# A change to a kernel

A Trainium2 kernel in raw Bass. Each change is traced through the code before it is run; then its result is given, and at the end why.

## The kernel

This version passes the check below. Parts that the changes do not touch are left out, as marked.

~~~python
from contextlib import ExitStack
import concourse.bass as bass
from concourse import mybir
P = 128
F = 128
HEADS, HD = 4, 32
J = 8
GE = J * P
U = 4
V = 8
C = 4
PN = 128
# ... lines 13 to 16 left out
B = 32
# ... lines 18 to 30 left out
def gnn_kernel(nc, x, src, dst, edge_attr, W, a, W_weight, b_weight, W_gate, b_gate, out):
    N, E = x.shape[0], src.shape[0]
    G = -(-E // (GE * U)) * U
    PAD = N + P
    PAD_SRC = -(-N // P) * P
    FULL, REST = E // GE, E % GE
    CH = [(k, min(P, G - k)) for k in range(0, G, P)]
    PADDED = [k for k, (g0, n) in enumerate(CH) if g0 + n > FULL]
    T = -(-N // NT)
    PN_LAST = (N - (T - 1) * NT) // C
    WINDOWS = -(-N // P)
    GU, GV = G // U, G // V
    GC = G + U
    TAIL = (G + 1) * GE - E
    KH = 2 * G + 4
    ZERO = -(-N // GU // 2) * 2
    assert N * F % (10 * P) == 0 and N % 10 == 0 and N <= ZERO * GU <= N + P and ZERO <= 2 * P and (N - (T - 1) * NT) % C == 0 and T % XU == 1 and T // XU >= 2
    assert G % V == 0 and GV >= 2 and FULL >= G - U and len(CH) == 2
    assert PAD_SRC < N + P and PAD_SRC < B * B * NODES_IN_BUCKET and (G + 1) * GE <= 2 * MIDDLE and TAIL % 4 == 0 and TAIL // 4 <= 4 * P and TAIL // 4 % 4 and U == 4
    with ExitStack() as ctx:
# ... lines 51 to 58 left out
        table0 = dram("table0", [N + P, TW])
        score_dst = dram("score_dst", [N + P, 3 * HEADS], BF16)
        x1 = dram("x1", [N + P, F])
        late = dram("late", [N + P, F])
        later = dram("later", [N + P, F])
        latest = dram("latest", [N + P, F])
        table_a = dram("table_a", [N + P, 2 * F])
        table_b = dram("table_b", [N + P, 2 * F])
        parts = dram("parts", [(G + 1) * GE, YW])
# ... lines 68 to 105 left out
        win_i = sb("win_i", [P, G + 1], I32)
# ... lines 107 to 136 left out
        nodes_w = sb("nodes_w", [P, U, 2 * F])
        ea = sb("ea", [P, U, J * F])
        gat = sb("gat", [P, U, J * TW])
        rows = sb("rows", [P, U, J, YW])
# ... lines 141 to 149 left out
        to_edge = sb("to_edge", [P, 2, GE])
        to_node = sb("to_node", [P, 2, GE])
        msg = sb("msg", [P, 2, GE])
# ... lines 153 to 164 left out
        to_edge_b = to_edge[:, 0, :].bitcast(BF16)[:, 0:GE]
# ... lines 166 to 170 left out
        sig = ea[:, 0:2, :].rearrange("p r (j f) -> p r j f", j=J)
# ... lines 172 to 179 left out
        ids = t0[:].rearrange("p s c f -> p (s c f)")[:, 0:2 * GE].bitcast(I32).rearrange("p (c e) -> p c e", c=2)
        rel_rows = tail[:].rearrange("p c f -> p (c f)")[:, 0:GE].bitcast(BF16).rearrange("p (c e) -> p c e", c=2)
        def prep_int(k):
            return rows[:, k].rearrange("p j f -> p (j f)")[:, 0:2 * GE].bitcast(I32).rearrange(
                "p (s e) -> p s e", s=2)
        def prep_real(k, s):
            return ea[:, 2 * k + s, :]
        diag = to_edge[:, 0, 0:4 * P].rearrange("p (c n) -> p c n", c=4)
        same = to_edge[:, 1, 0:2 * P].rearrange("p (h n) -> p h n", h=2)
        iota_u = msg[:, 1, 0:B * J]
        masked = msg[:, 1, B * J:3 * B * J].rearrange("p (h b u) -> p h b u", h=2, b=B)
        prep_low = to_node[:].rearrange("p a b -> p (a b)")[:, 0:G * J].bitcast(I32)
        prep_tmp = msg[:, 0, :]
        consts, weights, w_ps, w_sb = sem("consts"), sem("weights"), sem("w_ps"), sem("w_sb")
        edges_in = sem("edges_in")
        prep_dve, prep_diag, prep_ps = sem("prep_dve"), sem("prep_diag"), sem("prep_ps")
        real_up, turned, idx_up = sem("real_up"), sem("turned"), sem("idx_up")
        hist_hot, hist_ps, hist_up, total_ps = sem("hist_hot"), sem("hist_ps"), sem("hist_up"), sem("total_ps")
        first_up, first_ps = sem("first_up"), sem("first_ps")
        counted_up, counted_ps = sem("counted_up"), sem("counted_ps")
        windows_known = sem("windows_known")
        tails = sem("tails")
        x_in = sems("x_in", XU)
        x_copied, t_stored = sem("x_copied"), sems("t_stored", XU)
        node_dve, node_var, node_std, node_xn = sem("node_dve"), sem("node_var"), sem("node_std"), sem("node_xn")
        node_rstd, node_scales, node_xd = sem("node_rstd"), sem("node_scales"), sem("node_xd")
        node_tp, node_ht, node_ps, half_up = sem("node_tp"), sem("node_ht"), sem("node_ps"), sem("half_up")
        node_out, scores_dve, scores_up = sem("node_out"), sem("scores_dve"), sem("scores_up")
        a_first, a_second, b_first, b_second = sem("a_first"), sem("a_second"), sem("b_first"), sem("b_second")
        nodes_done = sem("nodes_done")
        past_waits = sem("past_waits")
        pass_dve = sems("pass_dve", 3)
        pass_go, pass_done = sems("pass_go", 3), sems("pass_done", 3)
        rel_up, ids_in = sems("rel_up", 2), sem("ids_in")
        spread_up, to_edge_up = sems("spread_up", 2), sems("to_edge_up", 2)
        slot_up, msgs0, expanded = sem("slot_up"), sem("msgs0"), sem("expanded")
        gathered, sdw_in = sems("gathered", V), sems("sdw_in", U)
        dve0, to_node0 = sem("dve0"), sem("to_node0")
        acc_up, copied0 = sem("acc_up"), sem("copied0")
        x1_in, x1_st = sem("x1_in"), sem("x1_st")
        hot_up, turned_ps, turned_sb = sem("hot_up"), sem("turned_ps"), sem("turned_sb")
        counts_ps = sem("counts_ps")
        run_dve, digits_up = sem("run_dve"), sem("digits_up")
        equal_ps, earlier_up, places_ps, picked_up, pos_up = (
            sem("equal_ps"), sem("earlier_up"), sem("places_ps"), sem("picked_up"), sem("pos_up"))
        ea_in, bw_in = sems("ea_in", U), sems("bw_in", U)
        ea_tp, ea_t, z1_up, part_up = sem("ea_tp"), sem("ea_t"), sem("z1_up"), sem("part_up")
        dve1, sidx_up = sem("dve1"), sem("sidx_up")
        placed = sems("placed", U)
        all_placed = sem("all_placed")
        rows_in, aw_in = sems("rows_in", U), sems("aw_in", U)
        back_up, near_up, to_node2, to_edge_ps, to_edge2 = sem("back_up"), sem("near_up"), sem("to_node2"), sem("to_edge_ps"), sem("to_edge2")
        z2_up, pre_up, acts, m_up = sem("z2_up"), sem("pre_up"), sem("acts"), sem("m_up")
        sum_up, copied2 = sem("sum_up"), sem("copied2")
        zeroed, added, sums_added = sem("zeroed"), sems("added", 4), sem("sums_added")
        both_in, out_st, both_added = sems("both_in", 6), sems("out_st", 6), sem("both_added")
        late_added = sem("late_added")
        N_PADS, N_CONST = 1 + 2 * len(PADDED), 29 + 2 * len(PADDED)
        N_WEIGHT = 16 * (1 + 2 * HEADS + 6 + 2)
        def used(t):
            return PN_LAST if isinstance(t, int) and t == T - 1 else PN
        def node_rows(table, t):
            return table[bass.ds(t * NT, used(t) * C), :].rearrange("(p c) f -> p (c f)", c=C)
        LAST, LC = 10, N * F // P // 10
        flat_rows = rows[:].rearrange("p s j f -> p (s j f)")
        flat_ea = ea[:].rearrange("p s f -> p (s f)")
        def last_rows(table, k):
            return table[k * (N // LAST):(k + 1) * (N // LAST), :].rearrange("r f -> (r f)").rearrange("(p e) -> p e", p=P)
        def sums_a(k):
            return flat_rows[:, k % 6 * LC:(k % 6 + 1) * LC]
        def sums_b(k):
            return (flat_ea if k % 2 else flat_gat)[:, k % 6 // 2 * LC:(k % 6 // 2 + 1) * LC]
        def sums_c(k):
            at = (to_node, to_edge, msg, xt, t0, hot)[k % 6]
            at = at[:].rearrange({3: "p a b -> p (a b)", 4: "p a b c -> p (a b c)"}[len(at.shape)])
            return (at.bitcast(F32) if k % 6 == 5 else at)[:, 0:LC]
        def sums_d(k):
            at = (srcf, dstf, src_i, pos, key, xn)[k % 6]
            at = at[:].rearrange({3: "p a b -> p (a b)", 4: "p a b c -> p (a b c)"}[len(at.shape)])
            return (at.bitcast(F32) if k % 6 in (2, 4) else at)[:, 0:LC]
        def turned_near(s):
# ... lines 261 to 266 stand in the diff
            sp.wait_ge(consts, N_PADS)
            for k, (g0, n) in enumerate(CH):
                full = max(0, min(n, FULL - g0))
                for s, arr in enumerate((src, dst)):
                    even = full // 16 * 16
                    sp.dma_start(prep_int(k)[0:even, s, :], arr[g0 * GE:(g0 + even) * GE].rearrange(
                        "(g e) -> g e", e=GE)).then_inc(edges_in, 16)
                    if even < full:
                        sp.dma_start(prep_int(k)[even:full, s, :], arr[(g0 + even) * GE:(g0 + full) * GE].rearrange(
                            "(g e) -> g e", e=GE)).then_inc(edges_in, 16)
                    else:
                        sp.sem_inc(edges_in, 16)
                    if REST and g0 <= FULL < g0 + n:
                        sp.dma_start(prep_int(k)[full:full + 1, s, 0:REST],
                                     arr[FULL * GE:E].rearrange("(g e) -> g e", g=1)).then_inc(edges_in, 16)
                    else:
                        sp.sem_inc(edges_in, 16)
            def load_nodes(layer, t, i, s):
                sp.wait_ge(node_xd, layer * T + t + 1)
                sp.wait_ge(node_xn, layer * T + t + 1)
                sp.dma_start(xt[0:used(t), s].rearrange("p c f -> p (c f)"),
                             node_rows(x1 if layer else x, t)).then_inc(x_in[s], 16)
            def nodes(layer):
                with sp.Fori(0, T // XU) as i:
                    for s in range(XU):
                        load_nodes(layer, XU * i + s, i, s)
                load_nodes(layer, T - 1, T // XU, 0)
                if layer == 0:
                    for k in range(LAST):
                        sp.dma_start(last_rows(x1, k), last_rows(x, k)).then_inc(x_copied, 16)
                sp.wait_ge(nodes_done, layer + 1)
            def window_start(g):
                return sp.value_load(win_i[0:1, bass.ds(g, 1)], min_val=0, max_val=N)
            nodes(0)
            for at, n, rows_of, e in ((0, FULL // 2, 2, 0), (FULL // 2, FULL % 2, 1, 0), (FULL // 2, 1, FULL % 2, REST)):
                first = at * 2 * GE + (FULL % 2 * GE if e else 0)
                if e:
                    sp.dma_start(ids[at:at + 1, FULL % 2, 0:e], dst[first:E].rearrange("(g e) -> g e", g=1)).then_inc(
                        ids_in, 16)
                elif n and rows_of:
                    sp.dma_start(ids[at:at + n, 0:rows_of, :], dst[first:first + n * rows_of * GE].rearrange(
                        "(p c e) -> p c e", c=rows_of, e=GE)).then_inc(ids_in, 16)
                else:
                    sp.sem_inc(ids_in, 16)
            passes = sp.value_load(passes_i[0:1, 0, 2:3], min_val=1, max_val=WINDOWS)
            with sp.Fori(0, passes) as w:
                sp.wait_ge(pass_go[0], w + 1)
                sp.sem_inc(past_waits, 1)
                with sp.Fori(0, GU) as i:
                    for table in (late, later, latest):
                        sp.dma_start(table[bass.ds(i * ZERO, ZERO), :].rearrange("(p c) f -> p (c f)", c=2),
                                     zeros[0:ZERO // 2, :]).then_inc(zeroed, 16)
                    for s in range(U):
                        sp.wait_ge(expanded, U * (w * GU + i) + s + 1)
                        sp.sem_inc(past_waits, 1)
                        first = window_start(U * i + s)
                        sp.dma_start(sdw[:, s, :], score_dst[bass.ds(first, P), :]).then_inc(sdw_in[s], 16)
# ... lines 324 to 372 stand in the diff
            sp.sem_inc(past_waits, 1)
            sp.wait_ge(all_placed, 1)
            def load_rows(g, s):
                sp.dma_start(rows[:, s].rearrange("p (a j) f -> p a (j f)", a=2), parts[bass.ds(g * GE, GE), :].rearrange(
                    "(a p j) f -> p a (j f)", a=2, j=J // 2)).then_inc(rows_in[s], 16)
            with sp.Fori(0, passes2) as w:
                sp.wait_ge(pass_go[2], w + 1)
                sp.sem_inc(past_waits, 1)
                with sp.Fori(0, GU) as i:
                    for s in range(U):
                        sp.wait_ge(pre_up, 2 * (U * (w * GU + i) + s + 1))
                        load_rows(U * i + s, s)
                        for side in range(2):
                            first = sp.value_load(win_src_i[0:1, bass.ds(2 * (U * i + s) + side, 1)], min_val=0, max_val=N)
                            sp.dma_start(nodes_w[side * H:(side + 1) * H, s, :], table_a[bass.ds(first, H), :]).then_inc(
                                aw_in[s], 16)
                sp.sem_inc(pass_done[2], 1)
            sp.wait_ge(pass_done[2], 2 * passes2 + 1)
            for k in range(LAST):
                if k >= 6:
                    sp.wait_ge(out_st[k % 6], 16 * (k // 6))
                sp.dma_start(sums_a(k), last_rows(x1, k)).then_inc(both_in[k % 6], 16)
                if k >= 5:
                    sp.wait_ge(both_added, k - 4)
                    sp.dma_start(last_rows(out, k - 5), sums_a(k - 5)).then_inc(out_st[(k - 5) % 6], 16)
            for k in range(LAST - 5, LAST):
                sp.wait_ge(both_added, k + 1)
                sp.dma_start(last_rows(out, k), sums_a(k)).then_inc(out_st[k % 6], 16)
            for k in range(6):
                sp.wait_ge(out_st[k], 16 * len(range(k, LAST, 6)))
        @block.gpsimd
        def _(pool):
            step = [0]
            def const(ins):
                step[0] += 1
                ins.then_inc(consts, 1)
                pool.wait_ge(consts, step[0])
            const(nc.gpsimd.memset(a_diag[:], 0.0))
            for k in PADDED:
                const(nc.gpsimd.memset(prep_int(k)[:, 0, :], PAD_SRC))
                const(nc.gpsimd.memset(prep_int(k)[:, 1, :], PAD))
            const(nc.gpsimd.memset(ones[:], 1.0))
            const(nc.gpsimd.memset(ones_b[:], 1.0))
            const(nc.gpsimd.memset(eps[:], EPS))
            const(nc.gpsimd.memset(less_three[:], -3.0))
            const(nc.gpsimd.iota(iota_n[:], [[1, P]], base=0, channel_multiplier=0,
                                 allow_small_or_imprecise_dtypes=True))
            const(nc.gpsimd.iota(iota_p[:], [[0, 1]], base=0, channel_multiplier=1,
                                 allow_small_or_imprecise_dtypes=True))
            const(nc.gpsimd.iota(place[:], [[GE // 2, KH]], base=0, channel_multiplier=0,
                                 allow_small_or_imprecise_dtypes=True))
            const(nc.gpsimd.iota(dump[:], [[P, J]], base=G * GE, channel_multiplier=1,
                                 allow_small_or_imprecise_dtypes=True))
            const(nc.gpsimd.iota(dump_k[:], [[P, J]], base=G * GE - MIDDLE, channel_multiplier=1,
                                 allow_small_or_imprecise_dtypes=True))
            const(nc.gpsimd.iota(iota_m[:], [[0, 4], [1, B]], base=0, channel_multiplier=0,
                                 allow_small_or_imprecise_dtypes=True))
            const(nc.gpsimd.iota(iota_u, [[0, B], [1, J]], base=0, channel_multiplier=0,
                                 allow_small_or_imprecise_dtypes=True))
            const(nc.gpsimd.affine_select(out=ident[:], in_=ones[:], pattern=[[-1, P]], compare_op=ALU.is_equal,
                                          fill=0.0, base=0, channel_multiplier=1))
            const(nc.gpsimd.affine_select(out=before_3[:], in_=ones[0:B, :].rearrange("p (r n) -> p r n", r=4),
                                          pattern=[[0, 4], [1, B]], compare_op=ALU.is_gt, fill=0.0, base=0,
                                          channel_multiplier=-1))
            const(nc.gpsimd.memset(before_b[:], 0.0))
            const(nc.gpsimd.affine_select(out=before_b[:], in_=before_b[:], pattern=[[0, 4], [1, P]],
                                          compare_op=ALU.is_gt, fill=FAR, base=0, channel_multiplier=-1))
            for d in range(2):
                const(nc.gpsimd.tensor_copy(iota_b[:, d], iota_n[:, 0:B].unsqueeze(2).to_broadcast([P, B, J])))
            const(nc.gpsimd.tensor_copy(ident_b[:], ident[:]))
            const(nc.gpsimd.memset(zeros[:], 0.0))
            for at, n, mask, less in ((0, B, LOW - 1, LOW // 2), (B, B, 0x3FFFF - (LOW - 1), MIDDLE), (2 * B, 2 * B, 0, 0)):
                const(nc.gpsimd.memset(masks[at:at + n, :], mask))
                const(nc.gpsimd.memset(middle[at:at + n, :], float(less)))
            const(nc.gpsimd.memset(tail[:], 0.0))
            const(nc.gpsimd.memset(tail[:, :, 2 * F:2 * F + 1], float(PAD_SRC)))
# ... lines 449 to 455 left out
            for s in range(XU):
                at = N + P // XU * s
                for table, empty, done in ((score_dst, zeros[:].bitcast(BF16)[0:P // XU, 0:3 * HEADS], t_stored),
                                           (table_b, zeros[0:P // XU, :], t_stored)):
                    pool.dma_start(table[at:at + P // XU, :], empty).then_inc(done[s], 16)
            pool.dma_start(table_a[N:N + P, :], zeros[:]).then_inc(tails, 16)
            pool.dma_start(x1[N:N + P, :], zeros[:, 0:F]).then_inc(tails, 16)
            pool.dma_start(table0[N:N + P, :], zeros[:, 0:TW]).then_inc(tails, 16)
            per = TAIL // 4
            whole = per // 4
            for k in range(4):
                at = E + k * per
                pool.dma_start(parts[at:at + 4 * whole, :].rearrange("(p c) f -> p c f", c=4),
                               tail[0:whole, :, :]).then_inc(placed[k], 16)
                pool.dma_start(parts[at + 4 * whole:at + per, :].rearrange("(p c) f -> p c f", p=1),
                               tail[0:1, 0:per % 4, :]).then_inc(placed[k], 16)
            def store_outs(layer, t, s):
                if layer == 0:
                    pool.wait_ge(scores_up, t + 1)
                    pool.sem_inc(past_waits, 1)
# ... lines 476 to 479 left out
                else:
                    pool.wait_ge(b_second, 2 * t + 4)
                    pool.sem_inc(past_waits, 1)
                    pool.dma_start(node_rows(table_b, t),
                                   ab[0:used(t), s, 1].rearrange("p c f -> p (c f)")).then_inc(t_stored[s], 16)
                    pool.wait_ge(a_second, 2 * t + 4)
                    pool.sem_inc(past_waits, 1)
                    pool.dma_start(node_rows(table_a, t),
                                   ab[0:used(t), s, 0].rearrange("p c f -> p (c f)")).then_inc(t_stored[s], 16)
            def nodes(layer):
                with pool.Fori(0, T // XU - 1) as i:
# ... lines 491 to 501 left out
            passes = pool.value_load(passes_i[0:1, 0, 2:3], min_val=1, max_val=WINDOWS)
            nc.gpsimd.memset(ids[FULL // 2 // 32 * 32:P], PAD).then_inc(nodes_done, 1)
            with pool.Fori(0, passes) as w:
                with pool.Fori(0, GV) as i:
                    for s in range(V):
                        pool.wait_ge(slot_up, w * G + V * i + s + 1)
                        pool.sem_inc(past_waits, 1)
                        for j in range(J):
                            nc.gpsimd.indirect_dma_start(
                                out=fetched(s)[:, j * TW:(j + 1) * TW], out_offset=None, in_=table0,
                                in_offset=bass.IndirectOffsetOnAxis(ap=sidx[:, s, j:j + 1], axis=0),
                            ).then_inc(gathered[s], 16)
            nodes(1)
            pool.sem_inc(nodes_done, 1)
            with pool.Fori(0, passes) as w:
                with pool.Fori(0, GU) as i:
                    turn = pool.snap(w * GU + i)
                    for s in range(U):
                        q = U * turn + s
                        pool.wait_ge(sidx_up, q + 1)
                        for j in range(J):
                            if j % 2 == 0:
                                pool.wait_ge(part_up, 4 * q + j // 2 + 5)
                                pool.sem_inc(past_waits, 1)
                            nc.gpsimd.indirect_dma_start(
                                out=parts, out_offset=bass.IndirectOffsetOnAxis(ap=sidx[:, s, j:j + 1], axis=0),
                                in_=rows[:, s, j, :], in_offset=None,
                                bounds_check=(G + 1) * GE - 1, oob_is_err=True,
                            ).then_inc(placed[s], 16)
            for s in range(U):
                pool.wait_ge(placed[s], 16 * J * GU * passes + 32)
            pool.sem_inc(all_placed, 1)
            passes2 = pool.value_load(passes_i[0:1, 1, 2:3], min_val=1, max_val=2 * WINDOWS)
            pool.wait_ge(zeroed, 48 * GU * passes)
            pool.sem_inc(past_waits, 1)
            for k, empty in enumerate((late[N:N + H, :], late[N + H:N + P, :], later[N:N + P, :], latest[N:N + P, :])):
                pool.dma_start(empty, zeros[0:empty.shape[0], 0:F]).then_inc(added[k], 16)
            with pool.Fori(0, passes2) as w:
                pool.wait_ge(pass_go[2], w + 1)
                pool.sem_inc(past_waits, 1)
                with pool.Fori(0, GV) as i:
                    turn = pool.snap(w * GV + i)
                    for s in range(V):
                        q = V * turn + s
                        first = [pool.value_load(win_src_i[0:1, bass.ds(2 * (V * i + s) + a, 1)], min_val=0, max_val=N)
                                 for a in range(2)]
                        pool.wait_ge(copied2, 2 * q + 4)
                        for a in range(2):
                            k = table_of[2 * s + a]
                            pool.wait_ge(added[k], 16 * (table_of.count(k) * turn + table_of[:2 * s + a].count(k)) + 16)
                            pool.sem_inc(past_waits, 1)
                            pool.dma_start((x1, late, later, latest)[k][bass.ds(first[a], H), :], sums[s][a * H:(a + 1) * H, :],
# ... lines 554 to 557 left out
                pool.sem_inc(pass_done[2], 1)
        @block.tensor
        def _(pe):
# ... lines 561 to 605 left out
            def nodes(layer):
# ... lines 607 to 612 left out
                with pe.Fori(0, T // XU - (1 - layer)) as i:
# ... lines 614 to 618 left out
            def spread_rel(phase, i, s):
                pick_row = ident_b[:, bass.ds(U // 2 * i + s // 2, 1)].to_broadcast([P, P])
                for h in range(2):
                    mmi = pe.matmul(spread[:, h, :], pick_row, rel_rows[:, s % 2, h * GE // 2:(h + 1) * GE // 2],
# ... lines 623 to 628 left out
            with pe.Fori(0, GU) as i:
# ... lines 630 to 648 left out
            passes = pe.value_load(passes_i[0:1, 0, 2:3], min_val=1, max_val=WINDOWS)
# ... lines 650 to 683 left out
            def by_dst_step(s, q, i, turn, w, first):
                if s > 0 or not first:
# ... lines 686 to 688 left out
                    if s > 1 or not first:
# ... lines 690 to 698 left out
                if s > 0 or not first:
                    match_keys((s - 1) % U, q - 1)
            with pe.Fori(0, passes) as w:
                pe.wait_ge(pass_go[0], w + 1)
                pe.sem_inc(past_waits, 1)
# ... lines 704 to 706 left out
                with pe.Fori(0, GU - 1) as i:
                    turn = pe.snap(w * GU + i + 1)
# ... lines 709 to 724 left out
            def turn_edges(s, q, turn):
                pe.wait_ge(ea_in[s], 32 * (turn + 1))
                for h in range(2):
                    pe.wait_ge(ea_t, 2 * q + h + 1)
                    for j in range(4 * h, 4 * h + 4):
                        mmi = pe.transpose(ps[:, 2 + h, (j % 4) * P:(j % 4 + 1) * P],
                                           ea[:, s, j * F:(j + 1) * F], ident[:])
                    mmi.then_inc(ea_tp, 1)
            def edge_products(s, q, f, i, turn):
                pe.wait_ge(to_edge_up[1], f + 1)
                spread_rel(1, i, s + 1)
                pe.wait_ge(bw_in[s], 16 * (turn + 1))
                pe.wait_ge(ea_t, 2 * q + 4)
                for k in range(4):
                    pe.wait_ge(part_up, 4 * q + k + 1)
                    for j in range(2 * k, 2 * k + 2):
# ... lines 741 to 743 left out
                        mmi = pe.matmul(z, to_edge[:, s % 2, j * P:(j + 1) * P], nodes_w[:, s, :],
                                        start=False, stop=True)
                    mmi.then_inc(z1_up, 1)
            with pe.Fori(0, passes) as w:
                pe.wait_ge(pass_go[1], w + 1)
                pe.sem_inc(past_waits, 1)
                spread_rel(1, 0, 0)
                turn_edges(0, w * G, w * GU)
                with pe.Fori(0, GU - 1) as i:
                    turn = pe.snap(w * GU + i)
# ... lines 754 to 757 left out
                turn = pe.snap(w * GU + GU - 1)
# ... lines 759 to 763 left out
            passes2 = pe.value_load(passes_i[0:1, 1, 2:3], min_val=1, max_val=2 * WINDOWS)
# ... lines 765 to 770 left out
            def add_sources(s, q, turn):
                pe.wait_ge(to_edge2, q + 1)
                pe.wait_ge(aw_in[s], 32 * (turn + 1))
                for u in range(J // 2):
                    if u % 2 == 0:
                        pe.wait_ge(pre_up, 2 * (U - 1) + 2 * q + u // 2 + 1)
                    for a in range(2):
                        mmi = pe.matmul(ps[:, 4 + u // 2 * 2 + a, (u % 2) * 2 * F:(u % 2 + 1) * 2 * F],
                                        to_edge[a * H:(a + 1) * H, s % 2, u * P:(u + 1) * P],
                                        nodes_w[a * H:(a + 1) * H, s, :], start=True, stop=True)
# ... lines 781 to 792 left out
            def by_src_step(s, q, turn, first):
                if s > 0 or not first:
                    add_sources((s - 1) % U, q - 1, turn if s > 0 else turn - 1)
                turn_over(s, q)
                if s >= 3 or not first:
                    sum_rows((s - 3) % U, q - 3)
            with pe.Fori(0, passes2) as w:
                for s in range(U):
                    by_src_step(s, w * G + s, w * GU, True)
                with pe.Fori(0, GU - 1) as i:
                    turn = pe.snap(w * GU + i + 1)
# ... lines 804 to 809 left out
        def _(act):
# ... lines 811 to 850 left out
            def turned_out(layer, t, s):
                act.wait_ge(node_tp, t + layer * T + 1)
                nc.scalar.activation(ht[:, s % 2], tp[:, 0:NT], ACT.Relu).then_inc(node_ht, 1)
            def outs(layer, t, i, s):
                act.wait_ge(t_stored[s], 32 * (i + slot_rounds(s, layer) + 1))
                if layer == 0:
                    act.wait_ge(node_ps, t + 1)
                    nc.scalar.activation(t0[0:PN, s], ps[0:PN, 0:C, 0:TW], ACT.Copy)
                    nc.scalar.activation(sd0[0:PN, s, :, 0, :], ps[0:PN, 0:C, TW:TW + HEADS], ACT.Copy)
                    nc.scalar.activation(sd_rest[0:PN, s], ps[0:PN, 0:C, TW:TW + HEADS], ACT.Copy).then_inc(node_out, 1)
                    return
                for h in range(2):
                    act.wait_ge(half_up, 2 * t + h + 1)
                    nc.scalar.activation(ab[0:PN, s, 0, 2 * h], ps[0:PN, 2 * h, 0:2 * F], ACT.Copy).then_inc(a_first, 1)
                    act.wait_ge(b_first, 2 * t + h + 1)
                    nc.scalar.activation(ab[0:PN, s, 0, 2 * h + 1], ps[0:PN, 2 * h + 1, 0:2 * F],
                                         ACT.Copy).then_inc(a_second, 1)
            def nodes(layer):
                def step(t, i, s, ahead=3):
                    turned_out(layer, t + 1, s + 1)
                    if ahead >= 2:
                        normalise(t + 2 + layer * T, (s + 2) % XU)
                    if ahead >= 3:
                        root(t + 3 + layer * T, (s + 3) % XU)
                    outs(layer, t, i, s)
                for k in range(3):
                    root(layer * T + k, k)
                    if k > 0:
                        normalise(layer * T + k - 1, k - 1)
                if layer == 0:
                    ids_out()
                turned_out(layer, 0, 0)
                with act.Fori(0, T // XU - 1) as i:
                    for s in range(XU):
                        step(XU * i + s, i, s)
                for s in range(XU):
                    step(T - 1 - XU + s, T // XU - 1, s, ahead=min(3, XU - s))
                outs(layer, T - 1, T // XU, 0)
            nodes(0)
            act.wait_ge(x_copied, 16 * LAST)
            act.wait_ge(nodes_done, 1)
            act.wait_ge(windows_known, 2)
            passes = act.value_load(passes_i[0:1, 0, 2:3], min_val=1, max_val=WINDOWS)
            with act.Fori(0, passes) as w:
                act.wait_ge(pass_go[0], w + 1)
                act.sem_inc(past_waits, 1)
                with act.Fori(0, GU) as i:
                    turn = act.snap(w * GU + i)
                    for s in range(U):
                        q = U * turn + s
                        act.sem_inc(past_waits, 1)
                        first = act.value_load(win_i[0:1, bass.ds(U * i + s, 1)], min_val=0, max_val=N)
                        for h in range(2):
                            act.wait_ge(turned_ps, 8 * q + 8)
                            nc.scalar.activation(hot_t[:, s % 2, 4 * h:4 * h + 4, :], turned_b[:, 4 * h:4 * h + 4, :],
                                                 ACT.Copy).then_inc(turned_sb, 1)
                        act.wait_ge(x1_st, 16 * (q + 1))
                        act.sem_inc(past_waits, 1)
                        act.dma_start(x1w[:], x1[bass.ds(first, P), :]).then_inc(x1_in, 16)
                        for h in range(2):
                            act.wait_ge(equal_ps, 2 * q + h + 1)
                            nc.scalar.activation(earlier[:, 4 * h:4 * h + 4, :].rearrange("p j e -> p (j e)"),
                                                 ps[:, 3 + 3 * h, :], ACT.Relu, bias=less_three[:]).then_inc(earlier_up, 1)
                        act.wait_ge(copied0, q + 3)
                        act.dma_start(x1[bass.ds(first, P), :], x1o[:]).then_inc(x1_st, 16)
                act.wait_ge(x1_st, 16 * (w * G + G + 1))
                act.sem_inc(pass_done[0], 1)
            nodes(1)
            def evict_turned(s, q):
                for h in range(2):
                    act.wait_ge(ea_tp, 2 * q + h + 1)
                    nc.scalar.activation(eat[:, s % 2, h, :], ps[:, 2 + h, :], ACT.Copy).then_inc(ea_t, 1)
            def evict_rows(s, q, turn):
                act.wait_ge(placed[s], 16 * J * turn + 32)
                for k in range(4):
                    act.wait_ge(z1_up, 4 * U + 4 * q + k + 1)
# ... lines 927 to 946 stand in the diff
                act.wait_ge(z2_up, 4 * q + 4)
                nc.scalar.activation(to_edge[:, s % 2, 0:512], turned_near(s), ACT.Copy).then_inc(to_edge2, 1)
            def gate(s, q):
                for h in range(2):
                    act.wait_ge(pre_up, 2 * U + 2 * q + h + 1)
                    nc.scalar.activation(sig[:, s % 2, 4 * h:4 * h + 4, :], pre[:, s % 2, 4 * h:4 * h + 4, F:2 * F],
                                         ACT.Sigmoid).then_inc(acts, 1)
            def evict_sums(s, q):
                act.wait_ge(sum_up, q + 5)
                act.wait_ge(sums_added, q + 1)
                for a in range(2):
                    nc.scalar.activation(sums[s][a * H:(a + 1) * H, :], ps[a * H:(a + 1) * H, 2 + a, 0:F],
                                         ACT.Copy).then_inc(copied2, 1)
            def count_back(s, g, round):
                act.wait_ge(rows_in[s], 16 * round + 16)
                for a in range(2):
                    ins = nc.scalar.activation(back[:, s, 4 * a:4 * a + 4],
                                               rows[:, s, 4 * a:4 * a + 4, 2 * F:2 * F + 1].rearrange("p u o -> p (u o)"),
                                               ACT.Identity, scale=-1.0, bias=win_src[:, bass.ds(2 * g + a, 1)])
                ins.then_inc(back_up, 1)
            def widen(s, q):
                act.wait_ge(sum_up, q + 1)
                nc.scalar.activation(by_src[:, s], near[:, s].rearrange("p a n u -> p u a n"), ACT.Copy).then_inc(near_up, 1)
            def by_src_step(v, q, g, turn, first, last):
                s = v % U
                evict_edges(s, q)
                if v < V - 1 or not last:
                    count_back((s + 1) % U, g + 1, 2 * turn + (v + 1) // U)
                if v > 0 or not first:
                    gate((s - 1) % U, q - 1)
                if v > 1 or not first:
                    widen((s - 2) % U, q - 2)
                if v >= 3 or not first:
                    evict_sums((v - 3) % V, q - 3)
            nc.scalar.activation(iota_h, iota_n[:, 0:H].unsqueeze(2).to_broadcast([P, H, J // 2]), ACT.Copy, scale=-1.0)
            with act.Fori(0, passes2) as w:
                act.wait_ge(pass_go[2], w + 1)
                act.sem_inc(past_waits, 1)
                count_back(0, 0, w * GU)
                for v in range(V):
                    by_src_step(v, w * G + v, v, w * GV, True, False)
                with act.Fori(0, GV - 2) as i:
                    turn = act.snap(w * GV + i + 1)
                    for v in range(V):
                        by_src_step(v, V * turn + v, V * i + V + v, turn, False, False)
                turn = act.snap(w * GV + GV - 1)
                for v in range(V):
                    by_src_step(v, V * turn + v, G - V + v, turn, False, True)
                gate(U - 1, w * G + G - 1)
                for k in range(2):
                    widen(U - 2 + k, w * G + G - 2 + k)
                for s in range(V - 3, V):
                    evict_sums(s, w * G + G - V + s)
            act.wait_ge(pass_done[2], 2 * passes2 + 1)
            act.sem_inc(past_waits, 1)
            for k in range(LAST):
                if k >= 6:
                    act.wait_ge(both_added, k - 5)
                act.dma_start(sums_b(k), last_rows(late, k)).then_inc(both_in[k % 6], 16)
                act.dma_start(sums_c(k), last_rows(later, k)).then_inc(both_in[k % 6], 16)
                act.dma_start(sums_d(k), last_rows(latest, k)).then_inc(both_in[k % 6], 16)
        @block.vector
        def _(dve):
            dve.sem_inc(expanded, U)
            dve.sem_inc(node_xd, XU)
            dve.sem_inc(picked_up, 2)
            dve.sem_inc(digits_up, 1)
            dve.sem_inc(z1_up, 4 * U)
            dve.sem_inc(pre_up, 2 * U)
            dve.sem_inc(z2_up, 8)
            dve.sem_inc(m_up, 2)
            dve.sem_inc(sum_up, 4)
            dve.sem_inc(near_up, 4)
            dve.sem_inc(sums_added, V - 2)
            dve.sem_inc(b_second, 2)
            for k in range(3):
                dve.sem_inc(pass_done[k], 1)
# ... lines 1024 to 1039 left out
            def group_limits():
                dve.wait_ge(edges_in, 96 * len(CH))
                link(nc.vector.memset(ends[:], 0.0))
                for k, (g0, n) in enumerate(CH):
                    e = prep_int(k)[0:n, 1, :]
                    link(nc.vector.tensor_reduce(ends[0:n, k:k + 1], e, AX.X, ALU.min))
                    link(nc.vector.scalar_tensor_tensor(prep_tmp[0:n], e, float(N), e, ALU.is_lt, ALU.mult))
# ... lines 1047 to 1052 left out
            def group_windows():
                dve.wait_ge(prep_ps, 1)
                link(nc.vector.memset(base[:, G:G + 1], float(N)))
# ... lines 1056 to 1068 left out
            def take_stats(layer, t, i, s):
# ... lines 1070 to 1075 left out
                dve.sem_inc(past_waits, 1)
# ... lines 1077 to 1108 left out
            def nodes(layer):
                def step(i, s, ahead=3, first=False):
# ... lines 1111 to 1114 left out
                    if layer == 0 and not first:
# ... lines 1116 to 1122 left out
                for s in range(XU):
                    step(0, s, first=s == 0)
                if layer == 0:
                    group_limits()
                with dve.Fori(0, T // XU - 2) as i:
# ... lines 1128 to 1139 left out
            def windows(phase, w, done):
                to, to_i, at, step = (win_src, win_src_i, start_src, H) if phase == 2 else (win, win_i, start, P)
                ops = 3 if phase == 2 else 7
                dve.wait_ge(pass_done[phase], done)
                nc.vector.tensor_scalar(to[:], at[:], float(N), None, ALU.min).then_inc(pass_dve[phase], 1)
                if phase < 2:
                    nc.vector.tensor_scalar(win_row[:], start_row[:], float(N), None, ALU.min).then_inc(
# ... lines 1147 to 1159 left out
                dve.sem_inc(pass_go[phase], 1)
            def relative(phase, of_edges, g, s):
                nc.vector.tensor_scalar(rel[:, s % U, :], of_edges, win[:, bass.ds(g, 1)], None, ALU.subtract).then_inc(
# ... lines 1163 to 1170 left out
            def dst_of(g):
                return dstf[:, bass.ds(g, 1), :].rearrange("p g j -> p (g j)")
            def next_gather(s, g):
                nc.vector.tensor_copy(sidx[:, s, :], src_i[:, bass.ds(g, 1), :].rearrange(
# ... lines 1175 to 1178 left out
            def one_hot(s, g):
                return nc.vector.tensor_tensor(
                    hot_j[:, s].rearrange("p j (d r) b -> p j d (r b)", d=2),
                    iota_m_ps.unsqueeze(1).unsqueeze(1).to_broadcast([P, J, 2, 2 * B]),
                    key[:, bass.ds(g, 1), :, :].rearrange("p g d j -> p j (g d)").unsqueeze(3).to_broadcast(
                        [P, J, 2, 2 * B]), ALU.is_equal)
            def one_hot_once(s, g):
                return nc.vector.tensor_tensor(
                    hot_r[:, s, 0:4:2], iota_b[:, 0:2], key[:, bass.ds(g, 1), :, :].rearrange(
                        "p g d j -> p (g d) j").unsqueeze(2).to_broadcast([P, 2, B, J]), ALU.is_equal)
            dve.sem_inc(hist_ps, U)
            with dve.Fori(0, GU) as i:
# ... lines 1191 to 1224 left out
            part = B // 4
            for r in range(4):
                ins = nc.vector.tensor_copy(ends_of[r * B:(r + 1) * B, :],
                                            total[r * B:(r + 1) * B, 3, r * part:(r + 1) * part])
# ... lines 1229 to 1232 left out
            for b in range(1, part):
                link(nc.vector.scalar_tensor_tensor(counted[:, b % 2, :], place[:], ends_of[:, b:b + 1],
                                                    counted[:, (b - 1) % 2, :], ALU.is_ge, ALU.add))
            assert part % 2 == 0
# ... lines 1237 to 1240 left out
            link(nc.vector.tensor_scalar(spans, start_src[:, 1:2 * G + 1], float(NODES_IN_BUCKET - 1), float(N - 1),
# ... lines 1242 to 1244 left out
            passes = dve.value_load(passes_i[0:1, 0, 2:3], min_val=1, max_val=WINDOWS)
            passes2 = dve.value_load(passes_i[0:1, 1, 2:3], min_val=1, max_val=2 * WINDOWS)
# ... lines 1247 to 1253 left out
            def pick(s, q, g):
# ... lines 1255 to 1257 left out
                nc.vector.tensor_reduce(pos[:, bass.ds(g, 1), :].rearrange("p g j -> p (g j)"), picked[:], AX.X,
# ... lines 1259 to 1289 left out
            def by_dst_step(v, q, g, turn, w, first):
                f = q + w
                s = v % U
                last = v > 0 or not first
                if last:
# ... lines 1295 to 1300 left out
                if last:
# ... lines 1302 to 1307 left out
                if last:
                    dve.wait_ge(expanded, U + q + 1)
                if v > 1 or not first:
                    dve.wait_ge(places_ps, q - 1)
                    pick((s - 2) % U, q - 2, g - 2)
                if last:
                    add_sums(q - 1)
            with dve.Fori(0, passes) as w:
# ... lines 1316 to 1320 left out
                with dve.Fori(0, GV - 1) as i:
                    turn = dve.snap(w * GV + i + 1)
# ... lines 1323 to 1339 left out
            with dve.Fori(0, passes) as w:
# ... lines 1341 to 1344 left out
                dve.wait_ge(nodes_done, 2)
                with dve.Fori(0, GU) as i:
                    turn = dve.snap(w * GU + i)
                    for s in range(U):
# ... lines 1349 to 1355 left out
                        nc.vector.tensor_tensor(shift[:], pos[:, bass.ds(g, 1), :].rearrange("p g j -> p (g j)"),
# ... lines 1357 to 1364 left out
                        nc.vector.tensor_copy(rows[:, s, :, 2 * F:2 * F + 1].rearrange("p j o -> p (j o)"),
                                              srcf[:, bass.ds(g, 1), :].rearrange("p g j -> p (g j)"))
# ... lines 1367 to 1369 left out
                        dve.wait_ge(z1_up, 4 * U + 4 * q)
# ... lines 1371 to 1390 left out
            def by_src_step(s, q, turn, first):
                compare(s, q, turn)
                if s > 0 or not first:
# ... lines 1394 to 1396 left out
                if s > 1 or not first:
                    gated((s - 2) % U, q - 2)
            with dve.Fori(0, passes2) as w:
# ... lines 1400 to 1402 left out
                with dve.Fori(0, GU - 1) as i:
                    turn = dve.snap(w * GU + i + 1)
# ... lines 1405 to 1436 left out
~~~

## The check

Each version is built for the chip and then run in the instruction-level simulator with its race detector on. The run must end, and the outputs must be finite and agree with the reference within bounds. A version can fail by a data race, a semaphore race, a deadlock, NaN or inf, wrong values, a read of memory that it has not written, or a refusal by the build. The simulator fills memory that was never written with NaN and refuses most reads of bytes that still belong to an earlier tile.

## Change 1, to the kernel above

~~~diff
--- before.py
+++ after.py
@@ -261,6 +261,22 @@
             return ps[:, s % 2, :].bitcast(BF16)[:, 0:4 * P]
         def slot_rounds(s, layer):
             return layer * (T // XU + (1 if s == 0 else 0))
+        def load_edges(queue, g, s, n):
+            whole, part = n // J, n % J
+            if n == GE:
+                whole, part = P // 2, J
+            last = whole + (P // 2 if n == GE else 1)
+            rows_of = edge_attr[bass.ds(g * GE, n), :] if n else None
+            if whole:
+                queue.dma_start(ea[0:whole, s, :], rows_of[0:whole * J, :].rearrange(
+                    "(p j) f -> p (j f)", j=J)).then_inc(ea_in[s], 16)
+            else:
+                queue.sem_inc(ea_in[s], 16)
+            if part:
+                queue.dma_start(ea[whole:last, s, 0:part * F], rows_of[whole * J:n, :].rearrange(
+                    "(p j) f -> p (j f)", j=part)).then_inc(ea_in[s], 16)
+            else:
+                queue.sem_inc(ea_in[s], 16)
         block = ctx.enter_context(nc.Block())
         @block.sync
         def _(sp):
@@ -324,49 +340,9 @@
                 sp.sem_inc(pass_done[0], 1)
             sp.wait_ge(pass_done[0], 2 * passes + 1)
             sp.sem_inc(past_waits, 1)
-            def load_edges(g, s, n):
-                whole, part = n // J, n % J
-                if n == GE:
-                    whole, part = P // 2, J
-                last = whole + (P // 2 if n == GE else 1)
-                rows_of = edge_attr[bass.ds(g * GE, n), :] if n else None
-                if whole:
-                    sp.dma_start(ea[0:whole, s, :], rows_of[0:whole * J, :].rearrange(
-                        "(p j) f -> p (j f)", j=J)).then_inc(ea_in[s], 16)
-                else:
-                    sp.sem_inc(ea_in[s], 16)
-                if part:
-                    sp.dma_start(ea[whole:last, s, 0:part * F], rows_of[whole * J:n, :].rearrange(
-                        "(p j) f -> p (j f)", j=part)).then_inc(ea_in[s], 16)
-                else:
-                    sp.sem_inc(ea_in[s], 16)
             for s in range(U):
-                load_edges(s, s, GE)
+                load_edges(sp, s, s, GE)
             nodes(1)
-            def load_window(turn, g, s):
-                sp.wait_ge(z1_up, 4 * (U * turn + s + 1))
-                sp.sem_inc(past_waits, 1)
-                first = window_start(g)
-                sp.dma_start(nodes_w[:, s, :], table_b[bass.ds(first, P), :]).then_inc(bw_in[s], 16)
-            def load_part(turn, g, s, n):
-                load_window(turn, g, s)
-                load_edges(g, s, n)
-            with sp.Fori(0, passes) as w:
-                sp.wait_ge(pass_go[1], w + 1)
-                sp.sem_inc(past_waits, 1)
-                for s in range(U):
-                    load_window(w * GU, s, s)
-                with sp.Fori(0, GU - 2) as i:
-                    for s in range(U):
-                        load_part(w * GU + i + 1, U * i + U + s, s, GE)
-                for s in range(U):
-                    g = G - U + s
-                    load_part(w * GU + GU - 1, g, s, GE if g < FULL else REST if g == FULL else 0)
-                for s in range(U):
-                    sp.wait_ge(z1_up, 4 * (U * (w * GU + GU) + s + 1))
-                    sp.sem_inc(past_waits, 1)
-                    load_edges(s, s, GE)
-                sp.sem_inc(pass_done[1], 1)
             passes2 = sp.value_load(passes_i[0:1, 1, 2:3], min_val=1, max_val=2 * WINDOWS)
             for s in range(U):
                 sp.wait_ge(ea_in[s], 32 * (passes * GU + 1))
@@ -927,20 +903,42 @@
                     nc.scalar.activation(rows[:, s, 2 * k:2 * k + 2, 0:2 * F],
                                          ps[:, 4 + k, :].rearrange("p (j f) -> p j f", j=2),
                                          ACT.Copy).then_inc(part_up, 1)
+            def load_window(turn, g, s):
+                act.wait_ge(z1_up, 4 * (U * turn + s + 1))
+                act.sem_inc(past_waits, 1)
+                start_node = act.value_load(win_i[0:1, bass.ds(g, 1)], min_val=0, max_val=N)
+                act.dma_start(nodes_w[:, s, :], table_b[bass.ds(start_node, P), :]).then_inc(bw_in[s], 16)
             with act.Fori(0, passes) as w:
+                act.wait_ge(pass_go[1], w + 1)
+                act.sem_inc(past_waits, 1)
+                for s in range(U):
+                    load_window(w * GU, s, s)
                 evict_turned(0, w * G)
-                with act.Fori(0, GU - 1) as i:
+                with act.Fori(0, GU - 2) as i:
                     turn = act.snap(w * GU + i)
                     for s in range(U):
                         q = U * turn + s
                         evict_turned(s + 1, q + 1)
                         evict_rows(s, q, turn)
+                        load_window(turn + 1, U * i + U + s, s)
+                        load_edges(act, U * i + U + s, s, GE)
+                turn = act.snap(w * GU + GU - 2)
+                for s in range(U):
+                    q, g = U * turn + s, G - U + s
+                    evict_turned(s + 1, q + 1)
+                    evict_rows(s, q, turn)
+                    load_window(turn + 1, g, s)
+                    load_edges(act, g, s, GE if g < FULL else REST if g == FULL else 0)
                 turn = act.snap(w * GU + GU - 1)
                 for s in range(U):
                     q = U * turn + s
                     if s < U - 1:
                         evict_turned(s + 1, q + 1)
                     evict_rows(s, q, turn)
+                    act.wait_ge(z1_up, 4 * (U * (turn + 1) + s + 1))
+                    act.sem_inc(past_waits, 1)
+                    load_edges(act, s, s, GE)
+                act.sem_inc(pass_done[1], 1)
             passes2 = act.value_load(passes_i[0:1, 1, 2:3], min_val=1, max_val=2 * WINDOWS)
             def evict_edges(s, q):
                 act.wait_ge(to_edge_ps, q + 1)
~~~

### Trace

1. The hunks, in order.
- Hunk 1: `load_edges` leaves the sync block and takes a `queue`. It touches `ea[:, s]`, `edge_attr` and `ea_in[s]`.
- Hunk 2: SP keeps the four first loads through `load_edges(sp, s, s, GE)` and loses its whole phase-1 loop: the waits on `pass_go[1]` and `z1_up`, the window loads into `nodes_w`, the edge loads, and `sp.sem_inc(pass_done[1], 1)`.
- Hunk 3: ACT gains `load_window`, waits on `pass_go[1]` and `z1_up`, issues window and edge loads after `evict_rows` (in the last turn edge loads alone), splits its loop into GU-2, one and one turns, and increments `pass_done[1]`.

2. Operands of `load_edges`. For n = GE = 1024: whole = 64, part = 8, last = 128. Two DMAs put 64 partitions each into `ea`, which is 32 for `ea_in[s]`. For n = REST or 0, each absent half is replaced by `queue.sem_inc(ea_in[s], 16)`, so every call adds 32. The body is the old one with `sp` replaced. These are plain copies without cast or transpose, and the Trainium skill's DMA page allows plain DMAs from ACT (HWDGE). A leading dimension of 64 uses 16 engines, and the wait is for the full count.

3. Trip counts. Old SP per pass and slot: one window first, then GU-2 plus one window loads; GU-2 plus one plus one edge loads. New ACT: the same first window, GU-2 trips, the turn GU-2 block, and a reload in the last turn. So `bw_in[s]` gains 16·GU and `ea_in[s]` gains 32·GU per pass. PE waits `16 * (turn + 1)` and `32 * (turn + 1)`; SP's `32 * (passes * GU + 1)` equals the SP load plus all of ACT's. The counts agree.

4. Group numbers. Trip i has turn w·GU+i and loads `U * i + U + s`, which is local turn i+1. i=0 loads groups 4..7. The last trip, i=GU-3, loads local turn GU-2. The second block, on local turn GU-2, loads G-U+s, the last four, with the short and empty cases handled there. The final block reloads groups 0..3. Nothing is skipped.

5. Could ACT block on its own loads? `evict_turned(s + 1, q + 1)` at s=3 needs slot 0 of the next turn: PE's `turn_edges` waits `ea_in[0]` at 32·(turn+2). ACT issued that at s=0 of the same turn, three steps earlier. For s=0..2, slot s+1 of this turn was issued one turn earlier, or by SP's first loads in turn 0 of pass 0. The first `evict_turned(0, w * G)` uses SP's load in pass 0, or the reload issued before `pass_done[1]` in later passes. No cycle arises there.

6. The `z1_up` waits. `dve.sem_inc(z1_up, 4 * U)` gives 16. `load_window(w * GU, s, s)` at w=0 asks for 4, 8, 12, 16, all met. After q = U·turn+s, `evict_rows` has waited for `4 * U + 4 * q + 4`, and `load_window(turn + 1, g, s)` asks 4·(U·turn+U+s+1) = 4U+4q+4, the same value. The final reload asks the same. For w ≥ 1 the first windows ask at most 4·(U·w·GU+4), reached by the previous pass. None of these can stall beyond what ACT already waited for.

7. `pass_go[1]` and `pass_done[1]`. `windows` on DVE waits `pass_done[phase]` and then does `dve.sem_inc(pass_go[phase], 1)`. `pass_done[1]` starts at 1 and ACT adds one per pass, as SP did. ACT now waits `pass_go[1]` before its first eviction; DVE reaches that after its own `nodes(1)`, whose ACT share is already issued. The exact call of `windows` for phase 1 is in left-out lines, but SP and PE waited for the same w+1. The read of `win_i` on ACT follows `pass_go[1]`, and its last read precedes `pass_done[1]`, so the rewrite is ordered too.

8. Overwrite hazards in `ea` and `nodes_w`. Does a new edge load meet PE transposes? `evict_turned` for that q waited `ea_tp` 2q+2, so the transposes of the slot have completed. Does the window load meet the matmuls reading `nodes_w[:, s, :]`? The full `z1_up` count of q is attached to the last matmul. Earlier DMA writes to the slots were waited for by PE before those matmuls, so write-after-write is ordered through PE. ACT's DMA queue need not be FIFO for this.

9. `ea_in[s]` is incremented by SP and then by ACT. Can both meet one wait? ACT's first load of slot s follows z1 of q=s, which follows PE's wait for 32. SP's increments are thus all in before ACT's begin; the queues do not overlap.

10. The removed order on `table_b`. Before, SP's window loads followed `sp.wait_ge(nodes_done, layer + 1)` with layer 1, and Pool raises that in `pool.sem_inc(nodes_done, 1)` after its `nodes(1)`. ACT has only its own `nodes(1)` and `pass_go[1]`. On DVE, `dve.wait_ge(nodes_done, 2)` is printed after the left-out lines where `windows` would be called, so `pass_go[1]` may come before it. Can ACT read rows that Pool still stores?

11. Following it. ACT's `outs(1, t, i, s)` waits `t_stored[s]` at 32·(i + slot_rounds + 1). The pads give 32, layer 0 gives `slot_rounds` rounds, so trip i=1 waits for the stores of t=s in layer 1. The last call, i=T//XU, slot 0, covers t=T-1-XU. What ACT does not wait for is about t=T-XU to T-1: the end rows of the table and nothing of t=0, since T//XU ≥ 2.

12. Which windows are read early? Only g=0..3 of pass 0. All later windows follow `z1_up` of q ≥ 0, that follows `to_edge_up[1]` on PE, and DVE's products in that loop follow its `nodes_done` wait. Windows 0..3 start at the least destination of their 1024 edges, by the `ALU.min` reduction in `group_limits`. Whether destinations come sorted or spread, the first groups start low, and 128 rows from there lie in the first node tiles, whose stores ACT waited for. The input order and NT are not printed, so this rests on data. A descending order would break it, which fits badly with the sorted-group design.

13. `table_b` pad rows N..N+P are stored before layer 0 and counted in the 32 that ACT waits for. `edge_attr` is an input. Both are safe.

14. SP after the removal. It goes from `nodes(1)` to the `ea_in` wait. Its phase-2 loads into `nodes_w` followed `z1_up` before; now the final `ea_in` values come from ACT loads issued after the last `z1_up` of each slot, so the order holds through them. `rows` loads follow `all_placed`. `sig` lies over `ea[:, 0:2]`; ACT writes it only after `pre_up`, which needs SP's `aw_in` loads, issued after the `ea_in` wait. That closes the last reloads against phase 2.

15. Weighing. The counts, slots and turns agree, and no wait is circular. The riskiest new access is the first `load_window` from `table_b` without `nodes_done` 2; the line closing it is `act.wait_ge(t_stored[s], 32 * (i + slot_rounds(s, layer) + 1))` for the low rows, given low first windows. A data race there is the main alternative. The forecast is a pass.

Verdict before the run: it passes the check (chance of passing: 73 in 100).

### Result

The version failed with a data race.

~~~text
RaceCondition: Single-core race (core 0)
WRITE(rows) without proper synchronization with prior op READ(rows) that updates t_stored0 to 480, but this WRITE only waited on t_stored0 >= 448. The prior op is SDMA packets on SWDGE queue 0 (qPoolDynamic) engines 0,1,2,3,4,5,6,7,8,9,10,11,12,13 (#1782 on engine 0).
Prior Instruction I-1213 :  PL DMACopy out=[dt.float32@table_a_set+3145728:[[1024, 53], [1, 1024]]] in=[dt.float32@rows_set:[[8224, 53], [1, 1024]]] queue=qPoolDynamic mode=Copy oob_is_err=True cce_op=AluOpType.bypass single_packet=False ant_dge_precooked=False  update:S[t_stored0]+=16
Current Instruction I-4693 : ACT Activation wait:S[z1_up]>=R[Activation_tmp_4690] out=[dt.float32@rows_set:[[8224, 128], [257, 2], [1, 256]]] in=[dt.float32@ps_set+2048:[[4096, 128], [1, 512]], 0, 1, 0] func=ActivationFunctionType.Copy  update:S[part_up]++1
~~~

## Trying a fix

Steps 10 and 11 noticed the lost `nodes_done` order, but weighed it only for `table_b`. The message concerns `rows`: Pool's last layer-1 store to `table_a` (53 partitions, the last tile) still reads `rows`, so `ab` likely lies over it, while the ACT copy in `evict_rows` writes it. That store takes `t_stored0` to 480. The last `outs` waits 32 less, 448, which covers only the slot's previous tile. Before the change, the copy's `z1_up` wait reached back through PE's `bw_in` to SP's window load, which SP issued after `nodes_done` 2. Moving `load_window` to ACT cut that chain. ACT must wait for `nodes_done` 2 itself. Placed before the phase-1 loop, the wait covers every slot's copy and the first `table_b` windows.

~~~diff
--- before.py
+++ after.py
@@ -904,4 +904,5 @@
                                          ps[:, 4 + k, :].rearrange("p (j f) -> p j f", j=2),
                                          ACT.Copy).then_inc(part_up, 1)
+            act.wait_ge(nodes_done, 2)
             def load_window(turn, g, s):
                 act.wait_ge(z1_up, 4 * (U * turn + s + 1))
~~~

SP used the same count as its guard, so `nodes_done` 2 likely follows Pool's wait for all layer-1 stores. ACT has issued its whole `nodes(1)` by then, and Pool needs nothing later from ACT to reach 2, so no cycle appears. No count or buffer changes. The remaining risk is a second order that SP's loop supplied through left-out lines, such as another alias of `nodes_w` or `ea`. The printed chains show none, so a pass is likely. Chance of passing: 82 in 100.

The patched version passed the check.

The run confirms that waiting for `nodes_done` 2 on ACT cures the reported race; the patched version was not run on a chip. The run did not test the `table_b` windows alone. That Pool finishes all layer-1 stores before raising the count rests on left-out lines, as the try's "likely" admits. ACT now starts no phase-1 work during the last stores. The original chain forbade the copies of `evict_rows` and SP's window loads in that time; `evict_turned(0, w * G)`, which writes `eat` and not `rows`, did not depend on `nodes_done` 2 and now waits too. All moved loads stay on ACT.

## Why change 1 failed

An engine may overwrite a buffer only after the DMA that reads it has finished reading. By the Trainium skill's DMA page, only the full completion count tells a waiting engine that all of a DMA's data has landed, so that is the count to wait for here. A chip would be exposed too: ACT could overwrite bytes that the store is still reading (not run). Before the change, `sp.wait_ge(nodes_done, layer + 1)`, passed before SP's window loads, protected ACT's copies.

The trace in hindsight. Step 10 found the lost wait but followed only the destination `table_b`. Steps 11 and 12 closed it on the assumption that the first windows lie low, which step 12 itself said rested on data. No step asked what else the wait had protected, namely the source `ab`. Step 11 had already listed the unfinished stores. Step 8 examined `ea` and `nodes_w` but not `rows`, which `evict_rows` writes.

Step 12's chain, by which every `z1_up` of q ≥ 0 follows DVE's `nodes_done` wait through `to_edge_up[1]`, was false for q=0. The reported eviction writes the start of `rows`, which is s=0 and k=0, so at q=0 it had waited for the first of the four `z1_up` increments of q=0, and it was still unordered with the store. That it is the eviction of q=0 is inferred, since the message prints the awaited count as a register. The DVE lines that raise `to_edge_up[1]` are left out. The window load of group 4 waits for all four increments of q=0, which PE issues after the same wait on `to_edge_up[1]`, so that chain did not cover it either.

The printed `dve.wait_ge(nodes_done, 2)` before DVE's own writes to `rows` was a sign that phase 1 needs that wait. The `table_b` exposure was a possible second fault that depends on the data and that the message does not name. The patched version's wait stands before those loads as well. Step 15 named a race as the main alternative, yet forecast a pass.

To carry over. When loads move from one queue to another, check every wait the old queue had passed before them, and follow both the sources and the destinations of the DMAs which that wait had covered. Do not close a missing wait on where the data is expected to lie.
